# A change to a kernel

A Trainium2 kernel in Tile for eight cores. Each change is traced through the code before it is run; then its result is given, and at the end why.

## The reference

~~~python
import numpy as np
import jax
import jax.numpy as jnp
def _softmax(x, axis=-1):
    return jax.nn.softmax(x, axis=axis)
def _gelu(x):
    return jax.nn.gelu(x, approximate=True)
def _silu(x):
    return jax.nn.silu(x)
def _sigmoid(x):
    return jax.nn.sigmoid(x)
def _layernorm(x, axis=-1, eps=1e-5):
    m = jnp.mean(x, axis=axis, keepdims=True)
    v = jnp.var(x, axis=axis, keepdims=True)
    return (x - m) / jnp.sqrt(v + eps)
def _scatter_add(tgt, idx, src, axis=0):
    return tgt.at[idx].add(src)
def _segment_sum(src, seg, n):
    return jax.ops.segment_sum(src, seg, n)
kernel_name = 'mk_conv_preact_d1_conv_nchw256_20b66c'
def setup_float32(seed: int = 0):
    np.random.seed(seed)
    _w = jnp.asarray
    def _rec_inputs():
        import jax
        import jax.numpy as jnp
        _gk = jax.random.key(0)
        x = -2.928e-05 + 0.1 * jax.random.normal(jax.random.fold_in(_gk, 1), (4, 256, 64, 64), jnp.float32)
        return x
    x = _rec_inputs()
    def _L0_conv_setup():
        import jax, jax.numpy as jnp
        import numpy as np
        B, C, H, W = (4, 256, 64, 64)
        CI = C // 2
        EPS = 1e-05
        key = jax.random.key(0)
        ks = jax.random.split(key, 3)
        return {'x': jax.random.normal(ks[0], (B, C, H, W), dtype=jnp.float32) * 0.1, 'g_w': jax.random.normal(ks[1], (CI, C), dtype=jnp.float32) * 0.05, 'g_b': jnp.zeros((CI,), dtype=jnp.float32), 'W_w': jax.random.normal(ks[2], (C, CI), dtype=jnp.float32) * 0.05, 'W_b': jnp.zeros((C,), dtype=jnp.float32), 'gamma': jnp.ones((C,), dtype=jnp.float32), 'beta': jnp.zeros((C,), dtype=jnp.float32)}
    _L0_conv_all = _L0_conv_setup()
    _L0_conv_in = {k: v for k, v in _L0_conv_all.items() if k in ('g_w', 'g_b', 'W_w', 'W_b', 'gamma', 'beta', )}
    del _L0_conv_all
    return {
        "x": x,
        "L0_conv_g_w": _L0_conv_in["g_w"],
        "L0_conv_g_b": _L0_conv_in["g_b"],
        "L0_conv_W_w": _L0_conv_in["W_w"],
        "L0_conv_W_b": _L0_conv_in["W_b"],
        "L0_conv_gamma": _L0_conv_in["gamma"],
        "L0_conv_beta": _L0_conv_in["beta"],
    }
def reference_float32(x, L0_conv_g_w, L0_conv_g_b, L0_conv_W_w, L0_conv_W_b, L0_conv_gamma, L0_conv_beta):
    import jax
    import jax.numpy as jnp
    def _L0_conv_ref(x, g_w, g_b, W_w, W_b, gamma, beta):
        import jax, jax.numpy as jnp
        import numpy as np
        B, C, H, W = (4, 256, 64, 64)
        CI = C // 2
        EPS = 1e-05
        b, c, h, w = x.shape
        n = h * w
        ci = g_w.shape[0]
        g_x = jnp.einsum('oc,bchw->bohw', g_w, x) + g_b[None, :, None, None]
        g_x = g_x.reshape(b, ci, n).transpose(0, 2, 1)
        theta = x.reshape(b, c, n).transpose(0, 2, 1)
        phi = x.reshape(b, c, n)
        f = jnp.einsum('bnc,bcm->bnm', theta, phi)
        attn = jax.nn.softmax(f, axis=-1)
        y = jnp.einsum('bnm,bmc->bnc', attn, g_x)
        y = y.transpose(0, 2, 1).reshape(b, ci, h, w)
        wy = jnp.einsum('oc,bchw->bohw', W_w, y) + W_b[None, :, None, None]
        mean = wy.mean(axis=(0, 2, 3))
        var = wy.var(axis=(0, 2, 3))
        wy = (wy - mean[None, :, None, None]) * jax.lax.rsqrt(var[None, :, None, None] + EPS)
        wy = wy * gamma[None, :, None, None] + beta[None, :, None, None]
        return wy + x
    def _gn(v, G=32, eps=1e-5):
        B_, C_, H_, W_ = v.shape
        g = v.reshape(B_, G, C_ // G, H_, W_)
        m = jnp.mean(g, axis=(2, 3, 4), keepdims=True)
        s = jnp.var(g, axis=(2, 3, 4), keepdims=True)
        return ((g - m) / jnp.sqrt(s + eps)).reshape(v.shape)
    def _ln_c(v, eps=1e-6):
        m = jnp.mean(v, axis=1, keepdims=True)
        s = jnp.var(v, axis=1, keepdims=True)
        return (v - m) / jnp.sqrt(s + eps)
    def _ln_t(v, eps=1e-5):
        m = jnp.mean(v, axis=-1, keepdims=True)
        s = jnp.var(v, axis=-1, keepdims=True)
        return (v - m) / jnp.sqrt(s + eps)
    def _to_tokens(v):
        B_, C_, H_, W_ = v.shape
        return v.reshape(B_, C_, H_ * W_).transpose(0, 2, 1)
    def _from_tokens(t, like):
        B_, C_, H_, W_ = like.shape
        return t.transpose(0, 2, 1).reshape(B_, C_, H_, W_)
    x = x + _L0_conv_ref(_gn(x), L0_conv_g_w, L0_conv_g_b, L0_conv_W_w, L0_conv_W_b, L0_conv_gamma, L0_conv_beta)
    return x
_drawn_inputs = setup_float32
def setup_float32(seed=0):
    import zlib
    import numpy as np
    out = dict(_drawn_inputs(seed))
    spreads = {'L0_conv_g_b': (0.0, 0.1),
     'L0_conv_W_b': (0.0, 0.1),
     'L0_conv_gamma': (1.0, 0.2),
     'L0_conv_beta': (0.0, 0.1)}
    factors = {}
    for name, (base, spread) in spreads.items():
        noise = np.random.default_rng([zlib.crc32(name.encode()), seed]).standard_normal(out[name].shape)
        drawn = base * np.exp(spread * noise) if base else spread * noise
        out[name] = jnp.asarray(drawn.astype(out[name].dtype))
    for name, factor in factors.items():
        out[name] = (out[name] * factor).astype(out[name].dtype)
    return out
def setup_inputs():
    return {k: jnp.asarray(v).astype(jnp.bfloat16) for k, v in setup_float32(0).items()}
def reference(**inputs):
    out = reference_float32(**{k: v.astype(jnp.float32) for k, v in inputs.items()})
    return jax.tree.map(lambda v: v.astype(jnp.bfloat16), out)
~~~

## The kernel

This version passes the check below.

~~~python
import numpy as np
import concourse.bass as bass
from concourse import mybir
from concourse.libnrt import get_dma_mask_from_physical, logical_to_physical_core_id, PhysicalAddress
F32 = mybir.dt.float32
BF = mybir.dt.bfloat16
AF = mybir.ActivationFunctionType
ALU = mybir.AluOpType
AX = mybir.AxisListType
PS = bass.MemoryType.PSUM
POOL = mybir.EngineType.Pool
NP = 4096
NTOT = 4 * NP
S_SH, T_SH, N_MID = 46.0, -34.0, 256.0
DIRECT = {0: [0, 1, 4, 5], 1: [1, 4, 5], 2: [2, 3, 6, 7], 3: [3, 6, 7], 4: [6, 7], 5: [6, 7], 6: [], 7: []}
def input_shard_spec():
    return {}
def kernel(tc, ins, outs):
    nc = tc.nc
    x, out = ins["x"], outs[0]
    xv = x.rearrange("b (h p) y w -> p b h (y w)", p=128)
    ov = out.rearrange("b (h p) y w -> p b h (y w)", p=128)
    with tc.tile_pool(name="keep", bufs=1) as kp, tc.tile_pool(name="wk", bufs=2) as wk, \
            tc.tile_pool(name="sm", bufs=4) as sm, \
            tc.tile_pool(name="pf", bufs=2, space=PS) as pf, \
            tc.tile_pool(name="pa", bufs=4, space=PS) as pa:
        def ftile():
            return pf.tile([128, 1024], F32, name="f", tag="f")
        def atile():
            return pa.tile([128, 512], F32, name="acc", tag="acc")
        pid = nc.partition_id()
        batch = pid // 2
        half = pid % 2
        nhalf = (pid + 1) % 2
        offs = [half * 2048, half * 2048 + 1024, nhalf * 1024 + 1024, nhalf * 3072]
        xs = kp.tile([128, 2, NP], BF, name="xs")
        for g in range(4):
            for k in range(2 if g == 3 else 1):
                w = 512 if g == 3 else 1024
                nc.sync.dma_start(out=xs[:, :, g * 1024 + k * 512:g * 1024 + k * 512 + w],
                                  in_=xv[:, bass.ds(batch, 1), :, bass.ds(offs[g] + k * 512, w)])
        gwr = kp.tile([128, 256], BF, name="gwr")
        nc.sync.dma_start(out=gwr[:], in_=ins["L0_conv_g_w"][:, :])
        wwr = kp.tile([128, 2, 128], BF, name="wwr")
        nc.sync.dma_start(out=wwr[:], in_=ins["L0_conv_W_w"].rearrange("(h p) c -> p h c", p=128))
        gb2 = kp.tile([128, 2, 2], BF, name="gb2")
        nc.sync.dma_start(out=gb2[:, 0, :], in_=ins["L0_conv_gamma"].rearrange("(h p) -> p h", p=128))
        nc.sync.dma_start(out=gb2[:, 1, :], in_=ins["L0_conv_beta"].rearrange("(h p) -> p h", p=128))
        xr = kp.tile([128, 3, 2, NP], BF, name="xr")
        cs = kp.tile([128, 2, 128], F32, name="cs")
        nc.gpsimd.memset(cs[:, 0], 0.125)
        nc.gpsimd.memset(cs[:, 1], 1.0)
        cgv = cs[:, 0].rearrange("p (j i) -> p j i", i=8)
        nc.gpsimd.affine_select(cgv, cgv, pattern=[[-8, 16], [0, 8]], compare_op=ALU.is_ge, fill=0.0, base=0, channel_multiplier=1)
        nc.gpsimd.affine_select(cgv, cgv, pattern=[[8, 16], [0, 8]], compare_op=ALU.is_ge, fill=0.0, base=7, channel_multiplier=-1)
        cg = kp.tile([128, 128], BF, name="cg")
        nc.gpsimd.tensor_copy(cg[:], cs[:, 0])
        nc.gpsimd.affine_select(cs[:, 1], cs[:, 1], pattern=[[-1, 128]], compare_op=ALU.is_equal, fill=0.0, base=0, channel_multiplier=1)
        idb = kp.tile([128, 128], BF, name="idb")
        nc.gpsimd.tensor_copy(idb[:], cs[:, 1])
        mhalf = kp.tile([128, 128], BF, name="mhalf")
        nc.gpsimd.memset(mhalf[:], -0.5)
        eps = kp.tile([128, 1], F32, name="eps")
        nc.vector.memset(eps[:], 1e-5)
        oneb = kp.tile([128, 1], BF, name="oneb")
        nc.vector.memset(oneb[:], 1.0)
        mh = kp.tile([128, 2], F32, name="mh")
        nc.vector.memset(mh[:], -0.5)
        wbias = kp.tile([128, 1], F32, name="wbias")
        nc.vector.memset(wbias[:], T_SH - N_MID / 2)
        st = kp.tile([128, 8, 6], F32, name="st")
        sa = kp.tile([128, 5], F32, name="sa")
        p1s = atile()
        for g in range(4):
            sl = slice(g * 1024, (g + 1) * 1024)
            for k in range(2):
                nc.vector.bn_stats(st[:, g * 2 + k, :], xs[:, 0, g * 1024 + k * 512:g * 1024 + (k + 1) * 512])
            for k in range(2 if g == 3 else 1):
                w = 512 if g == 3 else 1024
                junk = wk.tile([128, 1024], BF, name="junk", bufs=2)
                nc.scalar.activation(junk[:, :w], xs[:, 1, g * 1024 + k * 512:g * 1024 + k * 512 + w], AF.Square, accum_out=sa[:, g + k:g + k + 1])
            for k in range(2):
                nc.tensor.matmul(p1s[:], cg[:], xs[:, 1, g * 1024 + k * 512:g * 1024 + (k + 1) * 512],
                                 start=(g == 0 and k == 0), stop=(g == 3 and k == 1))
        s1 = kp.tile([128, 1], F32, name="s1")
        junk = wk.tile([128, 1024], BF, name="junk", bufs=2)
        nc.scalar.activation(junk[:, 0:512], p1s[:], AF.Identity, accum_out=s1[:])
        mv = kp.tile([128, 2, 2], F32, name="mv")
        nc.vector.tensor_reduce(mv[:, 1, 1:2], sa[:], axis=AX.X, op=ALU.add)
        nc.vector.bn_aggr(mv[:, 0, :], st[:].rearrange("p k s -> p (k s)"))
        msq = kp.tile([128, 1], F32, name="msq")
        nc.vector.tensor_tensor(msq[:], mv[:, 0, 0:1], mv[:, 0, 0:1], ALU.mult)
        nc.vector.tensor_tensor(mv[:, 0, 1:2], mv[:, 0, 1:2], msq[:], ALU.add)
        nc.vector.tensor_scalar(mv[:, 1, 1:2], mv[:, 1, 1:2], 1.0 / NP, None, op0=ALU.mult)
        nc.vector.memset(mv[:, 1, 0:1], 0.0)
        pg = atile()
        nc.tensor.matmul(pg[:, 0:4], cs[:, 0], mv[:].rearrange("p h s -> p (h s)"), start=True, stop=True)
        gm = kp.tile([128, 2, 2], F32, name="gm")
        nc.vector.tensor_copy(gm[:].rearrange("p h s -> p (h s)"), pg[:, :4])
        nc.vector.tensor_scalar(gm[:, 1, 0:1], s1[:], 1.0 / NP, None, op0=ALU.mult)
        ab = kp.tile([128, 2, 2], F32, name="ab")
        va = kp.tile([128, 2], F32, name="va")
        nc.vector.tensor_tensor(va[:], gm[:, :, 0], gm[:, :, 0], ALU.mult)
        nc.vector.scalar_tensor_tensor(va[:], gm[:, :, 1], 1e-5, va[:], op0=ALU.add, op1=ALU.subtract)
        nc.gpsimd.tensor_tensor(ab[:, 0, :], va[:], mh[:], ALU.pow)
        nc.vector.scalar_tensor_tensor(ab[:, 1, :], gm[:, :, 0], -1.0, ab[:, 0, :], op0=ALU.mult, op1=ALU.mult)
        aball = kp.tile([128, 8, 4], F32, name="aball")
        nc.gpsimd.memset(aball[:], 0.0)
        with tc.collective(replica_groups=[list(range(8))], shared_outs=[aball[:]], sems=1) as cc:
            cc.remote_dma_broadcast_einops(aball[:], ab[:].rearrange("p s h -> p (s h)"), remote_sem=cc.sems[0], repeat="R p f -> S p R f")
            cc.wait_inc(cc.sems[0], 16, acquire=[aball[:]], expected_ns=2000)
        gwT = kp.tile([128, 2, 128], BF, name="gwT")
        WT = kp.tile([128, 2, 128], BF, name="WT")
        for h in range(2):
            pt = atile()
            ptb = pt[:].bitcast(BF)
            nc.tensor.transpose(ptb[:, :128], gwr[:, h * 128:(h + 1) * 128], idb[:])
            nc.tensor.transpose(ptb[:, 128:256], wwr[:, h, :], idb[:])
            nc.scalar.copy(gwT[:, h, :], ptb[:, :128])
            nc.scalar.copy(WT[:, h, :], ptb[:, 128:256])
        UP = kp.tile([128, 16384], BF, name="UP")
        u = UP[:, 0:8192].rearrange("p (h n) -> p h n", h=2)
        phr = UP[:, 8192:16384].bitcast(F32)
        rb = kp.tile([128, 32], F32, name="rb")
        nn = kp.tile([128, 32], F32, name="nn")
        wcol = kp.tile([128, 32], F32, name="wcol")
        gk = kp.tile([128, 32, 132], BF, name="gk")
        u2s = {}
        def prelude(g):
            sl = slice(g * 1024, (g + 1) * 1024)
            eng = nc.vector if g % 2 == 0 else nc.gpsimd
            for h in range(2):
                eng.tensor_scalar(u[:, h, sl], xs[:, h, sl], ab[:, 0, h:h + 1], ab[:, 1, h:h + 1], op0=ALU.mult, op1=ALU.add)
            u2 = wk.tile([128, 2, 1024], BF, name="u2", tag="T", bufs=9)
            for h in range(2):
                if g != 2:
                    eng.tensor_tensor(u2[:, h, :], u[:, h, sl], u[:, h, sl], ALU.mult)
                else:
                    nc.scalar.activation(u2[:, h, :], xs[:, h, sl], AF.Square, scale=ab[:, 0, h:h + 1], bias=ab[:, 1, h:h + 1])
            pn = atile()
            for k in range(8):
                for h in range(2):
                    nc.tensor.matmul(pn[:, k:k + 1], u2[:, h, k * 128:(k + 1) * 128], oneb[:], start=(h == 0), stop=(h == 1))
            ts = slice(g * 8, (g + 1) * 8)
            nc.vector.tensor_scalar(rb[:, ts], pn[:, :8], -0.5, S_SH, op0=ALU.mult, op1=ALU.add)
            nc.vector.tensor_scalar(nn[:, ts], pn[:, :8], N_MID + 130.0, None, op0=ALU.min)
            nc.scalar.activation(wcol[:, ts], nn[:, ts], AF.Exp, bias=wbias[:], scale=0.5)
            if g < 3:
                for k in range(2):
                    f = atile()
                    for h in range(2):
                        nc.tensor.matmul(f[:], mhalf[:], u2[:, h, k * 512:(k + 1) * 512], start=(h == 0), stop=(h == 1))
                    nc.scalar.copy(phr[:, g * 1024 + k * 512:g * 1024 + (k + 1) * 512], f[:])
            for k4 in range(2):
                f = atile()
                t4 = g * 8 + k4 * 4
                for k in range(4):
                    for h in range(2):
                        nc.tensor.matmul(f[:, k * 128:(k + 1) * 128], u[:, h, (t4 + k) * 128:(t4 + k + 1) * 128], gwT[:, h, :], start=(h == 0), stop=(h == 1))
                nc.vector.tensor_tensor(gk[:, t4:t4 + 4, 0:128], f[:].rearrange("p (k c) -> p k c", k=4),
                                        wcol[:, t4:t4 + 4].unsqueeze(2).broadcast_to([128, 4, 128]), ALU.mult)
            nc.gpsimd.tensor_copy(gk[:, ts, 128:129], wcol[:, ts].unsqueeze(2))
        prelude(0)
        prelude(2)
        psend = kp.tile([128, 16, 129], F32, name="psend")
        precv = kp.tile([128, 16, 129], F32, name="precv")
        yT = kp.tile([128, 4, 512], BF, name="yT")
        ws = kp.tile([128, 2, 5, 6], F32, name="ws")
        wsall = kp.tile([128, 8, 60], F32, name="wsall")
        T = {}
        loads = [(b, h) for b in range(3) for h in range(2)]
        def qkdiag(j):
            e = wk.tile([128, 4, 512], BF, name="e", bufs=4)
            t = wk.tile([128, 16, 128], BF, name="T", bufs=9)
            keys, low = [], []
            for tt in range(2):
                f = ftile()
                for i in range(2):
                    r = tt * 2 + i
                    k0, c0 = j * 512 + r * 128, r * 128
                    fr = f[:, i * 512 + c0:(i + 1) * 512]
                    for h in range(2):
                        nc.tensor.matmul(fr, u[:, h, k0:k0 + 128], u[:, h, k0:(j + 1) * 512], start=(h == 0), stop=(h == 1))
                    fs = wk.tile([128, 512], F32, name="fs", tag="fs")
                    nc.vector.tensor_tensor(fs[:, c0:], fr, phr[:, k0:(j + 1) * 512], ALU.add)
                    nc.scalar.activation(e[:, r, c0:], fs[:, c0:], AF.Exp, bias=rb[:, j * 4 + r:j * 4 + r + 1])
                    keys.append((j * 4 + r, lambda q, r=r: e[:, r, q * 128:(q + 1) * 128], tuple(range(r, 4))))
                    if r < 3:
                        nc.sync.dma_start_transpose(out=t[:, r * 4 + r + 1:r * 4 + 4, :], in_=e[:, r, c0 + 128:])
            for c in range(1, 4):
                low.append((j * 4 + c, lambda q, c=c: t[:, q * 4 + c, :], tuple(range(c))))
            return keys, low
        def qkb(j, b):
            cj = slice(j * 512, (j + 1) * 512)
            e = wk.tile([128, 4, 512], BF, name="e", bufs=4)
            for tt in range(2):
                f = ftile()
                for i in range(2):
                    k0 = b * 512 + (tt * 2 + i) * 128
                    for h in range(2):
                        nc.tensor.matmul(f[:, i * 512:(i + 1) * 512], u[:, h, k0:k0 + 128], u[:, h, cj], start=(h == 0), stop=(h == 1))
                fs = wk.tile([128, 2, 512], F32, name="fs", tag="fs")
                nc.vector.tensor_tensor(fs[:], f[:].rearrange("p (i n) -> p i n", i=2),
                                        phr[:, cj].unsqueeze(1).broadcast_to([128, 2, 512]), ALU.add)
                for i in range(2):
                    kt = b * 4 + tt * 2 + i
                    nc.scalar.activation(e[:, tt * 2 + i, :], fs[:, i, :], AF.Exp, bias=rb[:, kt:kt + 1])
            t = wk.tile([128, 4, 4, 128], BF, name="T", bufs=9)
            nc.sync.dma_start_transpose(out=t[:].rearrange("p q c r -> p (q c) r"), in_=e[:].rearrange("p t n -> p (t n)"))
            T[(j, b)] = t
            if loads:
                lb, lh = loads.pop(0)
                tc.keep_in_program_order(nc.sync.dma_start(out=xr[:, lb, lh, :], in_=xv[:, lb + 1, lh, :]))
            return [(b * 4 + t_, lambda q, e=e, t_=t_: e[:, t_, q * 128:(q + 1) * 128], (0, 1, 2, 3)) for t_ in range(4)]
        def tkeys(j, only=None):
            keys = []
            for (a, b), t in T.items():
                if b == j and only in (None, a):
                    keys += [(a * 4 + c, lambda q, t=t, c=c: t[:, q, c, :], (0, 1, 2, 3)) for c in range(4)]
            return keys
        def av(keys, acc, first, last, qs=(0, 1, 2, 3)):
            mm = [(kt, q, lhs) for kt, lhs, kq in keys for q in kq if q in qs]
            for n, (kt, q, lhs) in enumerate(mm):
                start = first and all(m[1] // 2 != q // 2 for m in mm[:n])
                stop = last and all(m[1] // 2 != q // 2 for m in mm[n + 1:])
                nc.tensor.matmul(acc[q // 2][:, (q % 2) * 256:(q % 2) * 256 + 129], lhs(q), gk[:, kt, :129], start=start, stop=stop)
        def aview(a):
            return a[:].rearrange("p (q c) -> p q c", q=2)[:, :, 0:129]
        stat_no = [0]
        def normalise(j, parts, q0=0):
            s, n = j - 4, 2 * len(parts)
            z = wk.tile([128, 4, 129], F32, name="z", bufs=1)
            for i, p in enumerate(parts):
                nc.vector.tensor_tensor(z[:, 2 * i:2 * i + 2, :], p, precv[:, s * 4 + q0 + 2 * i:s * 4 + q0 + 2 * i + 2, :], ALU.add)
            rd = sm.tile([128, 4, 1], F32, name="rd")
            nc.vector.tensor_scalar(z[:, :n, 128:129], z[:, :n, 128:129], 1e-37, None, op0=ALU.max)
            nc.vector.reciprocal(rd[:, :n], z[:, :n, 128:129])
            y = wk.tile([128, 4, 128], BF, name="y")
            if j == 4:
                nc.vector.tensor_tensor(y[:, :n], z[:, :n, 0:128], rd[:, :n].broadcast_to([128, n, 128]), ALU.mult)
            else:
                for q in range(n):
                    nc.scalar.activation(y[:, q, :], z[:, q, 0:128], AF.Copy, scale=rd[:, q, :])
            return y, rd
        def project(j, y, n=4, q0=0):
            s = j - 4
            f = ftile()
            fb = f[:, 0:512].bitcast(BF)
            for q in range(n):
                nc.tensor.transpose(fb[:, q * 128:(q + 1) * 128], y[:, q, :], idb[:])
            yt = yT[:, s, q0 * 128:(q0 + n) * 128]
            nc.vector.tensor_copy(yt, fb[:, 0:n * 128])
        def stats(j, n=4, q0=0):
            yt = yT[:, j - 4, q0 * 128:(q0 + n) * 128]
            f = ftile()
            for h in range(2):
                nc.tensor.matmul(f[:, h * 512:h * 512 + n * 128], WT[:, h, :], yt, start=True, stop=True)
            for h in range(2):
                nc.vector.bn_stats(ws[:, h, stat_no[0], :], f[:, h * 512:h * 512 + n * 128])
            stat_no[0] += 1
        def half_columns(js):
            for j in js:
                acc = [atile(), atile()]
                up, low = qkdiag(j)
                tk = tkeys(j)
                av(up, acc, True, False)
                for n, b in enumerate(DIRECT[j][1:]):
                    av(qkb(j, b), acc, False, n == len(DIRECT[j]) - 2 and not tk)
                    if n == 0:
                        av(low, acc, False, False)
                if tk:
                    av(tk, acc, False, True)
                for i in range(2):
                    nc.vector.tensor_copy(psend[:, j * 4 + 2 * i:j * 4 + 2 * i + 2, :], aview(acc[i]))
        half_columns((0, 1))
        prelude(1)
        prelude(3)
        yp = kp.tile([128, 8, 129], F32, name="yp")
        for j in (4, 5):
            acc = [atile(), atile()]
            av(tkeys(j), acc, True, True)
            for i in range(2):
                q0 = (j - 4) * 4 + 2 * i
                nc.scalar.copy(yp[:, q0:q0 + 2, :], aview(acc[i]))
        half_columns((2, 3))
        tiles = [(b, gg, h) for b in range(4) for gg in range(4) for h in range(2)]
        def res(b, gg, h):
            sl = slice(gg * 1024, (gg + 1) * 1024)
            return xs[:, h, sl] if b == 0 else xr[:, b - 1, h, sl]
        A1 = kp.tile([128, 4, 2], F32, name="A1")
        for b in range(4):
            nc.gpsimd.tensor_scalar(A1[:, b, :], aball[:, 2 * b, 0:2], 1.0, None, op0=ALU.add)
        for b, gg, h in tiles:
            nc.gpsimd.tensor_scalar(res(b, gg, h), res(b, gg, h), A1[:, b, h:h + 1], aball[:, 2 * b, 2 + h:3 + h], op0=ALU.mult, op1=ALU.add)
        tc.keep_in_program_order(nc.gpsimd.memset(wsall[:], 0.0))
        def arms():
            for arm in tc.SwitchCoreId([POOL], n=128):
                log = arm.logical
                base = log - log % 8
                def to(r):
                    me = logical_to_physical_core_id(log, 0)
                    ph = logical_to_physical_core_id(base + r, 0)
                    pa_ = PhysicalAddress.from_phys(ph)
                    mask = 0xFFFF if ph == me else get_dma_mask_from_physical(me, ph)
                    return dict(pid=pa_.pnc, routing_id=pa_.rid, dma_engine_mask=mask)
                n0 = 0
                for r in range(8):
                    a_, b_ = logical_to_physical_core_id(base + r, 0), logical_to_physical_core_id(base, 0)
                    n0 += 16 if a_ == b_ else bin(get_dma_mask_from_physical(a_, b_)).count("1")
                yield log % 8, to, n0
        with tc.collective(replica_groups=[list(range(8))], shared_outs=[precv[:]], sems=1, alternate_barrier_sems=True) as cc:
            (r_ex,) = cc.sems
            for rank, to, n0 in arms():
                peer = rank ^ 1
                d1 = 0 if rank % 2 else 8
                cc.remote_dma(precv[:, d1:d1 + 8, :], psend[:, 0:8, :], remote_sem=r_ex, **to(peer))
                d2 = 8 if rank % 2 else 0
                cc.remote_dma(precv[:, d2:d2 + 8, :], psend[:, 8:16, :], remote_sem=r_ex, **to(peer))
                cc.wait_inc(r_ex, 32, acquire=[precv[:]], expected_ns=3500)
        for i in range(2):
            nc.gpsimd.tensor_tensor(precv[:, 4 * i:4 * i + 4, :], precv[:, 4 * i:4 * i + 4, :], yp[:, 4 * i:4 * i + 4, :], ALU.add)
        def views(acc):
            return [aview(a) for a in acc]
        yall = UP[:].rearrange("p (r n) -> p r n", r=8)
        PEO = mybir.EngineType.PE
        with tc.manual_schedule(engines={PEO}):
            k46 = qkb(4, 6)
            k47 = qkb(4, 7)
            acc4 = [atile(), atile()]
            av(k46, acc4, True, False)
            k56 = qkb(5, 6)
            av(k47, acc4, False, True)
            acc6 = [atile(), atile()]
            av(tkeys(6, 2), acc6, True, False)
            k57 = qkb(5, 7)
            sdum = sm.tile([128, 1], F32, name="sdum")
            nc.scalar.activation(sdum[:], k57[3][1](3)[:, 0:1], AF.Sqrt)
            av(tkeys(6, 3), acc6, False, False)
            y4, _ = normalise(4, views(acc4))
            acc5 = [atile(), atile()]
            av(k56, acc5, True, False)
            project(4, y4)
            stats(4)
            av(k57, acc5, False, True)
            av(tkeys(6, 4), acc6, False, False)
            y5, _ = normalise(5, views(acc5))
            acc7 = [atile(), atile()]
            for a in (2, 3, 4):
                av(tkeys(7, a), acc7, a == 2, False)
            project(5, y5)
            stats(5)
            av(tkeys(6, 5), acc6, False, True)
            y6, rd6 = normalise(6, views(acc6))
            av(tkeys(7, 5), acc7, False, True, qs=(0, 1))
            av(tkeys(7, 5), acc7, False, True, qs=(2, 3))
            project(6, y6)
        with tc.collective(replica_groups=[list(range(8))], shared_outs=[UP[:], wsall[:]], sems=2, alternate_barrier_sems=True) as cc:
            r_y, r_m = cc.sems
            for rank, to, n0 in arms():
                for s in range(3):
                    cc.remote_dma(yall[:, rank, s * 512:(s + 1) * 512], yT[:, s, :], remote_sem=r_y, **to(0))
            y70, _ = normalise(7, views(acc7[:1]), 0)
            y71, _ = normalise(7, views(acc7[1:]), 2)
            project(7, y70, 2, 0)
            project(7, y71, 2, 2)
            stats(6)
            stats(7, 2, 0)
            stats(7, 2, 2)
            for rank, to, n0 in arms():
                cc.remote_dma(wsall[:, rank, :], ws[:].rearrange("p h k s -> p (h k s)"), remote_sem=r_m, **to(0))
                cc.remote_dma(yall[:, rank, 1536:2048], yT[:, 3, :], remote_sem=r_y, **to(0))
                if rank == 0:
                    cc.wait_inc(r_m, n0, acquire=[wsall[:]], expected_ns=1500)
                    cc.wait_inc(r_y, 4 * n0, acquire=[UP[:]], expected_ns=1800)
        SRC = {2: (0, 0), 3: (0, 1), 1: (1, 0), 0: (1, 1)}
        KIND = "BCBABCABCBACBCAB"
        with tc.If(pid == 0):
            mw = kp.tile([128, 2, 2], F32, name="mw")
            for h in range(2):
                nc.vector.bn_aggr(mw[:, h, :], wsall[:, :, h * 30:(h + 1) * 30])
            sd = kp.tile([128, 2], F32, name="sd")
            nc.scalar.activation(sd[:], mw[:, :, 1], AF.Sqrt, bias=eps[:])
            sc = kp.tile([128, 2], F32, name="sc")
            nc.vector.reciprocal(sc[:], sd[:])
            nc.vector.tensor_tensor(sc[:], sc[:], gb2[:, 0, :], ALU.mult)
            dg = kp.tile([128, 2, 128], BF, name="dg")
            for h in range(2):
                nc.vector.tensor_scalar(dg[:, h, :], cs[:, 1], sc[:, h:h + 1], None, op0=ALU.mult)
            tb = kp.tile([128, 2], F32, name="tb")
            nc.vector.tensor_tensor(tb[:], sc[:], mw[:, :, 0], ALU.mult)
            nc.vector.tensor_tensor(tb[:], gb2[:, 1, :], tb[:], ALU.subtract)
            Ws = kp.tile([128, 2, 128], BF, name="Ws")
            p1 = atile()
            for h in range(2):
                nc.tensor.matmul(p1[:, h * 128:(h + 1) * 128], wwr[:, h, :], dg[:, h, :], start=True, stop=True)
            nc.scalar.copy(Ws[:], p1[:, 0:256].rearrange("p (h c) -> p h c", h=2))
            for n, (b, gg, h) in enumerate(tiles):
                rr, part = SRC[gg]
                sl = slice(gg * 1024, (gg + 1) * 1024)
                r = res(b, gg, h)
                o = wk.tile([128, 1024], BF, name="o", tag="T", bufs=9)
                kind = KIND[n % 16]
                if kind == "B":
                    for k in range(2):
                        k5 = slice(k * 512, (k + 1) * 512)
                        f = atile()
                        nc.tensor.matmul(f[:], Ws[:, h, :], yall[:, 2 * b + rr, part * 1024 + k * 512:part * 1024 + (k + 1) * 512], start=True, stop=True)
                        nc.vector.scalar_tensor_tensor(o[:, k5], f[:], tb[:, h:h + 1], r[:, k5], op0=ALU.add, op1=ALU.add)
                else:
                    f = ftile()
                    for k in range(2):
                        k5 = slice(k * 512, (k + 1) * 512)
                        if kind == "C":
                            nc.tensor.matmul(f[:, k5], idb[:], r[:, k5], start=True, stop=False)
                        nc.tensor.matmul(f[:, k5], Ws[:, h, :], yall[:, 2 * b + rr, part * 1024 + k * 512:part * 1024 + (k + 1) * 512],
                                         start=(kind == "A"), stop=True)
                    nc.scalar.activation(o[:], f[:], AF.Identity, bias=tb[:, h:h + 1])
                    if kind == "A":
                        nc.vector.tensor_tensor(o[:], o[:], r, ALU.add)
                nc.sync.dma_start(out=ov[:, b, h, sl], in_=o[:])
~~~

## The check

Each version is built for the chip and then run in the instruction-level simulator with its race detector on. The run must end, and the outputs must be finite and agree with the reference within bounds. A version can fail by a data race, a semaphore race, a deadlock, NaN or inf, wrong values, a read of memory that it has not written, or a refusal by the build. The simulator fills memory that was never written with NaN and refuses most reads of bytes that still belong to an earlier tile. Tile gives a tile its slot at its first write; tiles of one tag take their slots in the order in which the code first writes them, while other ready work may be reordered; a deadlock over slots is found when the kernel is built.

## Change 1, to the kernel above

~~~diff
--- before.py
+++ after.py
@@ -47,6 +47,9 @@
         nc.sync.dma_start(out=gb2[:, 0, :], in_=ins["L0_conv_gamma"].rearrange("(h p) -> p h", p=128))
         nc.sync.dma_start(out=gb2[:, 1, :], in_=ins["L0_conv_beta"].rearrange("(h p) -> p h", p=128))
         xr = kp.tile([128, 3, 2, NP], BF, name="xr")
+        for b in range(2):
+            for h in range(2):
+                nc.sync.dma_start(out=xr[:, b, h, :], in_=xv[:, b + 1, h, :])
         cs = kp.tile([128, 2, 128], F32, name="cs")
         nc.gpsimd.memset(cs[:, 0], 0.125)
         nc.gpsimd.memset(cs[:, 1], 1.0)
@@ -131,12 +134,15 @@
             eng = nc.vector if g % 2 == 0 else nc.gpsimd
             for h in range(2):
                 eng.tensor_scalar(u[:, h, sl], xs[:, h, sl], ab[:, 0, h:h + 1], ab[:, 1, h:h + 1], op0=ALU.mult, op1=ALU.add)
-            u2 = wk.tile([128, 2, 1024], BF, name="u2", tag="T", bufs=9)
+            u2 = xr[:, 2, :, sl]
             for h in range(2):
                 if g != 2:
                     eng.tensor_tensor(u2[:, h, :], u[:, h, sl], u[:, h, sl], ALU.mult)
                 else:
                     nc.scalar.activation(u2[:, h, :], xs[:, h, sl], AF.Square, scale=ab[:, 0, h:h + 1], bias=ab[:, 1, h:h + 1])
+        def prelude2(g):
+            sl = slice(g * 1024, (g + 1) * 1024)
+            u2 = xr[:, 2, :, sl]
             pn = atile()
             for k in range(8):
                 for h in range(2):
@@ -160,15 +166,17 @@
                 nc.vector.tensor_tensor(gk[:, t4:t4 + 4, 0:128], f[:].rearrange("p (k c) -> p k c", k=4),
                                         wcol[:, t4:t4 + 4].unsqueeze(2).broadcast_to([128, 4, 128]), ALU.mult)
             nc.gpsimd.tensor_copy(gk[:, ts, 128:129], wcol[:, ts].unsqueeze(2))
-        prelude(0)
-        prelude(2)
+        for g in (0, 2, 1, 3):
+            prelude(g)
+        for g in (0, 2):
+            prelude2(g)
         psend = kp.tile([128, 16, 129], F32, name="psend")
         precv = kp.tile([128, 16, 129], F32, name="precv")
         yT = kp.tile([128, 4, 512], BF, name="yT")
         ws = kp.tile([128, 2, 5, 6], F32, name="ws")
         wsall = kp.tile([128, 8, 60], F32, name="wsall")
         T = {}
-        loads = [(b, h) for b in range(3) for h in range(2)]
+        loads = [(h, k) for h in range(2) for k in range(2)]
         def qkdiag(j):
             e = wk.tile([128, 4, 512], BF, name="e", bufs=4)
             t = wk.tile([128, 16, 128], BF, name="T", bufs=9)
@@ -208,9 +216,10 @@
             t = wk.tile([128, 4, 4, 128], BF, name="T", bufs=9)
             nc.sync.dma_start_transpose(out=t[:].rearrange("p q c r -> p (q c) r"), in_=e[:].rearrange("p t n -> p (t n)"))
             T[(j, b)] = t
-            if loads:
-                lb, lh = loads.pop(0)
-                tc.keep_in_program_order(nc.sync.dma_start(out=xr[:, lb, lh, :], in_=xv[:, lb + 1, lh, :]))
+            if j > 1 and loads:
+                lh, lk = loads.pop(0)
+                lsl = slice(lk * 2048, (lk + 1) * 2048)
+                tc.keep_in_program_order(nc.sync.dma_start(out=xr[:, 2, lh, lsl], in_=xv[:, 3, lh, lsl]))
             return [(b * 4 + t_, lambda q, e=e, t_=t_: e[:, t_, q * 128:(q + 1) * 128], (0, 1, 2, 3)) for t_ in range(4)]
         def tkeys(j, only=None):
             keys = []
@@ -273,8 +282,8 @@
                 for i in range(2):
                     nc.vector.tensor_copy(psend[:, j * 4 + 2 * i:j * 4 + 2 * i + 2, :], aview(acc[i]))
         half_columns((0, 1))
-        prelude(1)
-        prelude(3)
+        prelude2(1)
+        prelude2(3)
         yp = kp.tile([128, 8, 129], F32, name="yp")
         for j in (4, 5):
             acc = [atile(), atile()]
~~~

### Trace

1. The diff, hunk by hunk.
 - Hunk 1 adds four `nc.sync.dma_start` into `xr[:, b, h, :]` for b, h in {0, 1}, straight after `xr` is declared.
 - Hunk 2 makes `u2` the view `xr[:, 2, :, sl]` instead of a tile of tag "T", and cuts `prelude` in two. The second part is `prelude2`, which starts at `pn = atile()`.
 - Hunk 3 runs `prelude` for g = 0, 2, 1, 3, then `prelude2` for 0 and 2. `loads` becomes four (h, k) pairs.
 - Hunk 4 issues the remaining loads only for j > 1, in pieces `xr[:, 2, lh, lsl]` of 2048 columns.
 - Hunk 5 replaces `prelude(1)`, `prelude(3)` by their `prelude2`.
 - No semaphore count, PSUM shape or collective is edited.

2. Are the early loads legal and complete? The destination `xr[:, b, h, :]` is [128, 4096] BF, and the source `xv[:, b + 1, h, :]` has the same shape and dtype. It is a plain copy from the sync queue, with no cast. The four trips are (0,0), (0,1), (1,0), (1,1), so planes 0 and 1 hold batches 1 and 2 whole. Nothing in `prelude` or `prelude2` names planes 0 or 1. Their first use is `res(b, gg, h)` for b = 1, 2 in the gpsimd `tensor_scalar`, a RAW dependency through the same tile. The loops leave Python names `b` and `h` behind, and both are rebound before any later use. This hunk stands.

3. Do the operands of the new `u2` fit? `xr` is [128, 3, 2, 4096]; `xr[:, 2, :, sl]` drops the plane and leaves [128, 2, 1024], the old tile's shape and dtype. `u2[:, h, :]` is a unit-step run of 1024 BF elements starting at an even element offset. The writers are DVE for g = 0, gpsimd for g = 1 and 3, and for g = 2 DVE writes `u` while ScalarE writes `u2`. All are SBUF targets, so gpsimd touches no PSUM. The matmul slice `u2[:, h, k * 128:(k + 1) * 128]` is [128, 128] stationary; the moving slice for `mhalf` is [128, 512]. Partitions come from dim 0 only. Legal.

4. Does `prelude2` lack a name that stayed in `prelude`? It uses `pn`, `u2`, `oneb`, `rb`, `nn`, `wcol`, `wbias`, `mhalf`, `phr`, `u`, `gwT`, `gk`, `ts`, `t4` and `f`. `sl` and `u2` are defined again at its top, and `ts` is set inside it. `eng` is used only in `prelude`. No name is missing.

5. Who writes the bytes that each `prelude2` reads?
 - g = 0: `xr[:, 2, :, 0:1024]`, written by `prelude(0)` on DVE.
 - g = 2: columns 2048:3072, written by ScalarE.
 - g = 1 and 3: columns 1024:2048 and 3072:4096, written by gpsimd, before `half_columns((0, 1))` in code and read after it.
 The danger is a load of batch 3 landing in between. In `half_columns((0, 1))` the `qkb` calls are (0,1), (0,4), (0,5), (1,4), (1,5). All have j ≤ 1, so `if j > 1 and loads` is false five times, and no load is issued there. The window is clean in program order.

6. The load pieces by hand. `loads` is [(0,0), (0,1), (1,0), (1,1)]. `half_columns((2, 3))` calls `qkb` for (2,3), (2,6), (2,7), (3,6), (3,7).
 - (2,3) writes plane 2, h = 0, columns 0:2048.
 - (2,6) writes h = 0, columns 2048:4096.
 - (2,7) writes h = 1, columns 0:2048.
 - (3,6) writes h = 1, columns 2048:4096.
 - (3,7) finds the list empty, as do the calls with j = 4, 5 inside `manual_schedule`.
 The source is `xv[:, 3, lh, lsl]`, batch 3 at the same columns. Every byte of plane 2 is overwritten with batch 3, and no squared value survives into `res(3, ...)`.

7. Can a piece land while PE still reads `u2`? Piece (0,0) covers groups 0 and 1 of h = 0. Its WAR partners are the `pn` and `mhalf` matmuls of `prelude2(0)` and `prelude2(1)`, and its WAW partners are the DVE and gpsimd squares. Piece (0,1) has groups 2 and 3. All of these accesses precede the piece in program order and go through the one tile `xr`, so Tile's access history makes the DMA wait for PE. The trailing gpsimd `tensor_scalar` on plane 2 waits for the DMA in turn. Aliasing through a single named tile keeps the dependence visible. No race is seen.

8. Could that new wait on the sync queue close a cycle? The piece at (2,3) waits for the matmuls of `prelude2(1)` and `prelude2(3)`. These need "acc" slots, released by copies of the earlier `half_columns((0, 1))` accumulators and by the `yp`-free prelude evacuations. Those need transposes on sync for j = 0, 1, all earlier than the piece. `prelude2(3)` does not need any transpose for j = 2. `keep_in_program_order` pins the piece after the transpose of (2,3). The wait is only backward.

9. PSUM tags. `prelude` now creates no PSUM tile. `prelude2(0)` makes `pn`, two `mhalf` tiles and two `gk` tiles, and `prelude2(2)` the same. Then come the accumulators, then `prelude2(1)` with five and `prelude2(3)` with three, because `g < 3` is false. That is the same "acc" sequence as before the change, with 4 slots. Within `prelude2` each tile is evacuated before it stops mattering, and no two accumulator pairs span it: `acc` of j = 1 is copied into `psend` before `prelude2(1)` in code.

10. "T" slots. The four `u2` tiles are gone, so pressure falls. During j = 0, 1 the tiles are diag0, (0,1), (0,4), (0,5), diag1, (1,4), (1,5): seven of nine. After `tkeys(4)` and `tkeys(5)` those are all released. Then diag2, (2,3), (2,6), (2,7), diag3, (3,6), (3,7) make seven more. Once diag2, diag3 and (2,3) are consumed, (2,6), (2,7), (3,6), (3,7), (4,6), (4,7), (5,6), (5,7) are eight. Nine slots suffice. The tag keeps its 4 KiB size because `t` is 4 KiB, so space does not grow.

11. Order of the moved work. `prelude(1)` and `prelude(3)` now write `u` and squares earlier. Their inputs `xs` and `ab` are ready by then, and nothing has yet altered `xs`: the in-place gpsimd `tensor_scalar` on `xs` comes much later. `half_columns((0, 1))` uses key blocks 0, 1, 4, 5, which are groups 0 and 2, and needs `gk`, `rb`, `phr` of those groups, all written by `prelude2(0)` and `prelude2(2)`. Groups 1 and 3 get theirs before `half_columns((2, 3))`. `phr` for group 3 is never read, since j ≤ 5.

12. Neighbouring hazards. The Trainium skill's page on DMA says two DMAs on one queue are not ordered by it; the pieces write disjoint regions, so no order between them is needed. Its GPSIMD page warns that consecutive Pool instructions are no barrier across cores. The gpsimd square reads `u` in the same partitions that its own core wrote, so that warning does not bite.

13. Weighing. Every byte of plane 2 has a clear life: squares, then PE reads, then batch 3, then the residual scaling. The riskiest new access is the DMA into `xr[:, 2, lh, lsl]` over squares that PE reads. It is closed by `if j > 1 and loads` together with the placement of `prelude2(1)` and `prelude2(3)` before `half_columns((2, 3))`, in one tracked tile. The forecast is that the version passes.

Verdict before the run: it passes the check (chance of passing: 92 in 100).

### Result

The version passed the check.

## Why change 1 passed

A near version produced NaN or inf:

~~~text
concourse.bass_interp.WorkerFailure: Worker process crashed during simulation: 1 (exit code 1), 2 (exit code 1), 3 (exit code 1), 4 (exit code 1), 5 (exit code 1), 6 (exit code 1), 7 (exit code 1), 8 (exit code 1)
Worker 1 raised bass_rust.NonfiniteError: dt.float32@fs_815_set:[[512, 128], [1, 512]]_acted has 128 nonfinite elements, 0.1953125%
(The other workers' errors are in this exception's `raised`, and on stderr.)
~~~

From that version to this one:

~~~diff
--- before.py
+++ after.py
@@ -217,5 +217,5 @@
             nc.sync.dma_start_transpose(out=t[:].rearrange("p q c r -> p (q c) r"), in_=e[:].rearrange("p t n -> p (t n)"))
             T[(j, b)] = t
-            if j > 0 and loads:
+            if j > 1 and loads:
                 lh, lk = loads.pop(0)
                 lsl = slice(lk * 2048, (lk + 1) * 2048)
~~~

The place that could most easily have broken is plane 2 of `xr`. It holds the squares until `prelude2(1)` and `prelude2(3)` read them, and later receives batch 3. The line `if j > 1 and loads` keeps loads out of `half_columns((0, 1))`, so every piece follows those reads in code, and Tile's dependency makes each piece wait for the reads of the bytes that it overwrites.

With `j > 0`, the calls (1,4) and (1,5) pop (0,0) and (0,1). Raw batch-3 values then fill h = 0 in all columns, before `prelude2(1)` and `prelude2(3)`. Tile orders those accesses properly, so nothing races: `prelude2` correctly reads the wrong data.

By estimate, the summed norm falls from about 256 to about 128. On the diagonal the exponent becomes about 256 - 64 + (46 - 64) = 174 instead of 256 - 128 + (46 - 128) = 46, and fp32 exp overflows near 88.

The message fits. Its `fs` has partition step 512, the `qkdiag` shape, and full width, so r = 0. It counts 128 bad elements of 65536, as many as a diagonal with one element per partition. The tile is likely j = 2, the first diagonal block of group 1. The rule comes from the code: program order decides which value a reused region holds.

On a chip. No chip run of this version is shown, and a pass in the simulator leaves that open.

The trace in hindsight. The forecast was right. Step 5 decided it, with step 6: five `qkb` calls at j ≤ 1 issue no load, and the pieces start at (2,3). The near version's run confirms that this window matters.

Step 8 is false where it says "The piece at (2,3) waits for the matmuls of `prelude2(1)` and `prelude2(3)`". That piece covers columns 0:2048 of h = 0, groups 0 and 1, so its readers are `prelude2(0)` and `prelude2(1)`; step 7 has this right. The conclusion on cycles is unharmed, and the pass settles that doubt for the build, as it does the slot counts of steps 9 and 10. Step 11 asks too much where it has `half_columns((0, 1))` need `phr` of groups 0 and 2: `phr` is indexed by query column, so j = 0 and 1 read only columns 0:1024, which are group 0. Its conclusion stands.

To carry over. When scratch data is parked in a buffer that a later load will fill, list every issue of that load, trip by trip, against the last read of the scratch in code order; tracked dependencies keep a wrong order faithfully and raise no race.
